# A change to a kernel

A Trainium2 kernel in raw Bass. Each change is traced through the code before it is run; then its result is given, and at the end why.

## The inputs

From the reference program:

~~~python
kernel_name = 'mk_recurrent_d1_jaxref_r8_101bc4'
_drawn_inputs = setup_inputs
def setup_inputs(seed: int=0):
    np.random.seed(seed)
    _w = jnp.asarray
    def _L0_attn_setup():
        import math
        import jax, jax.numpy as jnp
        import numpy as np
        B, N, D, H = (8, 128, 256, 16)
        d = D // H
        key = jax.random.key(seed)
        ks = jax.random.split(key, 4)
        scale = 1.0 / math.sqrt(D)
        x = jax.random.normal(ks[0], (B, N, D), dtype=jnp.float32)
        Wq = jax.random.normal(ks[1], (D, D), dtype=jnp.float32) * scale
        Wk = jax.random.normal(ks[2], (D, D), dtype=jnp.float32) * scale
        Wv = jax.random.normal(ks[3], (D, D), dtype=jnp.float32) * scale
        bq = jnp.zeros((D,), dtype=jnp.float32)
        bk = jnp.zeros((D,), dtype=jnp.float32)
        bv = jnp.zeros((D,), dtype=jnp.float32)
        return {'x': x, 'Wq': Wq, 'bq': bq, 'Wk': Wk, 'bk': bk, 'Wv': Wv, 'bv': bv}
    _L0_attn_in = _L0_attn_setup()
    def _L0_ffn_setup():
        import jax, jax.numpy as jnp
        import numpy as np
        E, H, I = (8, 256, 512)
        TOP_K = 1
        B, S = (1, 256)
        key = jax.random.key(seed)
        ks = jax.random.split(key, 7)
        std = 0.02
        return {'hidden_states': jax.random.normal(ks[0], (B, S, H), dtype=jnp.float32), 'router_w': jax.random.normal(ks[1], (E, H), dtype=jnp.float32) * std, 'gate_up_proj': jax.random.normal(ks[2], (E, H, 2 * I), dtype=jnp.float32) * std, 'down_proj': jax.random.normal(ks[3], (E, I, H), dtype=jnp.float32) * std, 'shared_gate_w': jax.random.normal(ks[4], (H, I), dtype=jnp.float32) * std, 'shared_up_w': jax.random.normal(ks[5], (H, I), dtype=jnp.float32) * std, 'shared_down_w': jax.random.normal(ks[6], (I, H), dtype=jnp.float32) * std}
    _L0_ffn_in = _L0_ffn_setup()
    _d = {'L0_attn_x': _L0_attn_in['x'], 'L0_attn_Wq': _L0_attn_in['Wq'], 'L0_attn_bq': _L0_attn_in['bq'], 'L0_attn_Wk': _L0_attn_in['Wk'], 'L0_attn_bk': _L0_attn_in['bk'], 'L0_attn_Wv': _L0_attn_in['Wv'], 'L0_attn_bv': _L0_attn_in['bv'], 'L0_ffn_router_w': _L0_ffn_in['router_w'], 'L0_ffn_gate_up_proj': _L0_ffn_in['gate_up_proj'], 'L0_ffn_down_proj': _L0_ffn_in['down_proj'], 'L0_ffn_shared_gate_w': _L0_ffn_in['shared_gate_w'], 'L0_ffn_shared_up_w': _L0_ffn_in['shared_up_w'], 'L0_ffn_shared_down_w': _L0_ffn_in['shared_down_w']}
    _x0 = _d['L0_attn_x']
    _d['L0_attn_x'] = jax.random.normal(jax.random.fold_in(jax.random.key(seed), 1), (16, 256, 256), dtype=_x0.dtype)
    del _x0
    return _d
def setup_inputs(seed=0):
    import zlib
    import numpy as np
    out = dict(_drawn_inputs(seed))
    spreads = {'L0_attn_bq': (0.0, 0.8), 'L0_attn_bk': (0.0, 0.8), 'L0_attn_bv': (0.0, 0.8)}
    factors = {'L0_attn_Wq': 8.0,
     'L0_attn_Wk': 8.0,
     'L0_attn_Wv': 8.0,
     'L0_ffn_router_w': 8.0,
     'L0_ffn_gate_up_proj': 8.0,
     'L0_ffn_down_proj': 8.0,
     'L0_ffn_shared_gate_w': 4.722,
     'L0_ffn_shared_up_w': 4.683,
     'L0_ffn_shared_down_w': 4.657}
    for name, (base, spread) in spreads.items():
        noise = np.random.default_rng([zlib.crc32(name.encode()), seed]).standard_normal(out[name].shape)
        drawn = base * np.exp(spread * noise) if base else spread * noise
        out[name] = jnp.asarray(drawn.astype(out[name].dtype))
    for name, factor in factors.items():
        out[name] = (out[name] * factor).astype(out[name].dtype)
    return out
~~~

## The kernel

This version passes the check below. Parts that the changes do not touch are left out, as marked.

~~~python
from contextlib import ExitStack
import concourse.bass as bass
from concourse import mybir
F32, F32R, I32 = mybir.dt.float32, mybir.dt.float32r, mybir.dt.int32
ACT = mybir.ActivationFunctionType
ALU = mybir.AluOpType
AX = mybir.AxisListType
P = 128
B, N, D, H = 16, 256, 256, 16
DH = D // H
T = B * N
TT = T // P
KD = D // P
E, F = 8, 512
KF = F // P
SLOTS = TT + E - 1
UH = 8
UNITS = B * H // UH
UW = UH * N
RING = 4
EPS = 1e-5
# ... lines 22 to 28 stand in the diff
        eng.wait_ge(sem, value)
def build(nc, x, wq, wk, wv, bq, bk, bv, rw, wgu, wdn, wsg, wsu, wsd, out):
    ctx = ExitStack()
    with ctx:
        at = [16512]
        def sb(name, shape, dt=F32):
            n = 4
            for k in shape[1:]:
                n *= k
            t = nc.alloc_sbuf_tensor_at(name, shape, dt, offset=at[0])
            at[0] += (n + 31) // 32 * 32
            assert at[0] <= SBUF_END, (name, at[0])
            return t
        def sem(name):
            return ctx.enter_context(nc.semaphore(name))
        xn_d = nc.dram_tensor("xn_d", [T, D], F32, kind="Internal").ap()
        xs_d = nc.dram_tensor("xs_d", [SLOTS * P, D], F32, kind="Internal").ap()
# ... lines 46 to 54 left out
        SG = late[:, 0:KD * 2 * F].rearrange("p (k f) -> p k f", k=KD)
        SD = late[:, KD * 2 * F:].rearrange("p (k f) -> p k f", k=KF)
        PT = late[:, 0:2048].rearrange("p (k c) -> p k c", k=2)
        xst = late[:, 2048:3072].rearrange("p (s j c) -> p s j c", s=2, j=2)
        wg_at = at[0]
        WG = sb("WG", [P, E, KD, 2 * F])
        WD = sb("WD", [P, E, KF, D])
# ... lines 62 to 70 stand in the diff
        var = sb("var", [P, TT])
        root = sb("root", [P, TT])
        rstd = sb("rstd", [P, TT])
        tmp = sb("tmp", [P, TT])
        lg = sb("lg", [P, TT, E])
        oh = sb("oh", [P, TT, E])
        em8 = sb("em8", [P, TT, E])
# ... lines 78 to 84 left out
        before = sb("before", [P, P])
# ... lines 86 to 93 left out
        QP = [sb(f"QP{w}", [P, UW], F32R) for w in range(RING)]
        KP = [sb(f"KP{w}", [P, UW], F32R) for w in range(RING)]
# ... lines 96 to 98 left out
        V = sb("V", [P, 2, 2, H, 2 * DH])
        WQKV = sb("WQKV", [P, 3, KD, D])
        RW = sb("RW", [P, KD, E])
# ... lines 102 to 121 left out
        o1 = sb("o1", [P, 2, D])
        ob = sb("ob", [P, 2, D])
        idx3 = sb("idx3", [P, 2], I32)
        ps = ctx.enter_context(nc.psum_tensor("ps", [P, 8, 512], F32))
        SA = [ps[:, 2 * a:2 * a + 2, :].rearrange("p b (h k) -> p (b h) k", k=N) for a in range(2)]
        ST, PV, MISC = 4, 6, 7
        x_in = [sem(f"x_in{c}") for c in range(4)]
# ... lines 129 to 135 stand in the diff
        pads_set = sem("pads_set")
        xst_in, xa_in = [sem(f"xst_in{p}") for p in range(2)], [sem(f"xa_in{p}") for p in range(2)]
        xt_ready, xt_copied = sem("xt_ready"), sem("xt_copied")
        qk_ready, qk_hi, qk_lo = sem("qk_ready"), sem("qk_hi"), sem("qk_lo")
        qk_out = [sem(f"qk_out{w}") for w in range(RING)]
        packed = [sem(f"packed{w}") for w in range(RING)]
        v_ready, v_copied = sem("v_ready"), sem("v_copied")
        s_ready, s_reduced = sem("s_ready"), sem("s_reduced")
        mt_ready, m_hi, m_lo = sem("mt_ready"), sem("m_hi"), sem("m_lo")
        m_in = [sem(f"m_in{w}") for w in range(RING)]
        st_ready, exp_done, pv_done, o_copied = sem("st_ready"), sem("exp_done"), sem("pv_done"), sem("o_copied")
        ot_ready, inv_done, normed, s_added, s_out = (sem("ot_ready"), sem("inv_done"), sem("normed"), sem("s_added"),
                                                      sem("s_out"))
        xr_ready, scattered = sem("xr_ready"), [sem(f"scattered{j}") for j in range(2)]
        wg_in, sh_in = sem("wg_in"), sem("sh_in")
        xin_in = [sem(f"xin_in{p}") for p in range(2)]
        xf_ready, xf_copied = sem("xf_ready"), sem("xf_copied")
        gate_ready, up_ready, silu_done, h_done = sem("gate_ready"), sem("up_ready"), sem("silu_done"), sem("h_done")
        ht_ready, ht_copied, y_ready, y_copied = sem("ht_ready"), sem("ht_copied"), sem("y_ready"), sem("y_copied")
        y_out = [sem(f"y_out{p}") for p in range(2)]
        idx_set = sem("idx_set")
        batches_sent, tiles_fetched = sem("batches_sent"), sem("tiles_fetched")
        r_in, fin_in = [sem(f"r_in{p}") for p in range(2)], [sem(f"fin_in{p}") for p in range(2)]
# ... lines 159 to 172 stand in the diff
        def exists(i, w, ahead):
            return not isinstance(i, int) or RING * i + w + ahead < UNITS
        def slot_use(i, w):
# ... lines 176 to 202 stand in the diff
            return (h, 0) if p else (h - 1, 1)
        def shared_use(h, p):
            return h - ((SLOTS + 1 - p) // 2 - 1)
        @block.sync
        def _(sp):
            xv = x.rearrange("(t p) c -> p t c", p=P)
            for c in range(4):
                sp.dma_start(x_all[:, 8 * c:8 * c + 8, :], xv[:, 8 * c:8 * c + 8, :]).then_inc(x_in[c], 16)
            for a, w in enumerate((wq, wk, wv)):
                sp.dma_start(WQKV[:, a, :, :], w.rearrange("(k p) c -> p k c", p=P)).then_inc(const_in, 16)
            sp.dma_start(RW[:, :, :], rw.rearrange("(k p) e -> p k e", p=P)).then_inc(const_in, 16)
# ... lines 214 to 228 stand in the diff
            def store_qk(i, w):
                s, _ = slot_use(i, w)
                sp.wait_ge(qk_hi, count(i, w, 1, 1))
                sp.wait_ge(qk_lo, count(i, w, 1, 1))
                sp.dma_start(qk_d[bass.ds(count(i, w), 1), :, :, :, :].rearrange("u a l p t -> p (u a l) t"),
                             stag[:, :, :, :].rearrange("p a l t -> p (a l) t").bitcast(F32)).then_inc(qk_out[s], 16)
# ... lines 235 to 247 left out
            def max_rows(i, w):
                s, _ = slot_use(i, w)
                sp.wait_ge(m_hi, count(i, w, 1, 1))
                sp.wait_ge(m_lo, count(i, w, 1, 1))
                for l in range(2):
                    sp.dma_start(QP[s][MROW + l:MROW + l + 1, :].bitcast(F32).rearrange("o (r q) -> o r q", q=P),
                                 mm[:, l, :].bitcast(F32)).then_inc(m_in[s], 16)
            for b in range(2):
# ... lines 256 to 273 stand in the diff
                    wait(sp, s_added, count(i, w, 1, 0))
                    if not (isinstance(i, int) and RING * i + w == 0):
# ... lines 276 to 283 stand in the diff
            def body(i):
# ... lines 285 to 309 stand in the diff
                    sp.dma_start(sl[:, p, :], s_d[bass.ds(row, P), :]).then_inc(fin_in[p], 16)
                    sp.dma_start(xl[:, p, :], x[bass.ds(row, P), :]).then_inc(fin_in[p], 16)
                if last == "routed":
                    sp.wait_ge(y_copied, q)
                    sp.dma_start(ys_d[bass.ds(q * P - P, P), :], yb[:, p1, :]).then_inc(y_out[p1], 16)
                if last == "shared":
                    sp.wait_ge(o_done, q - FIRST_SHARED)
                    sp.dma_start(out[bass.ds(q * P - (1 + FIRST_SHARED) * P, P), :], ob[:, p1, :])\
                      .then_inc(o_out[p1], 16)
            turn.engine = sp
            turns(turn)
            for p in range(2):
                sp.wait_ge(o_out[p], 16 * TT // 2)
# ... lines 323 to 329 stand in the diff
            g.iota(em8i[:, :, :], pattern=[[0, TT], [1, E]], base=-E, channel_multiplier=0).then_inc(pool_const, 1)
            g.iota(steps_i[:, :, :], pattern=[[0, E], [P, TT]], base=0, channel_multiplier=0).then_inc(pool_const, 1)
            g.iota(slot_i[:, :, :], pattern=[[1, SLOTS + 1], [0, E]], base=0, channel_multiplier=0)\
             .then_inc(pool_const, 1)
# ... lines 334 to 342 left out
            pool.wait_ge(pads_set, 2 * RING)
            g.memset(V[:, :, :, :, DH:DH + 1].rearrange("p a b h c -> p (a b h) c"), 1.0).then_inc(pads_set, 1)
            pool.wait_ge(pads_set, 2 * RING + 1)
            for w in range(RING):
# ... lines 347 to 357 stand in the diff
                for j in range(2):
                    wait(pool, scattered[j], b * 16)
                    g.tensor_copy(idx2[:, j:j + 1], dest[:, bass.ds(b * 2 + j, 1)]).then_inc(xr_ready, 1)
                    g.tensor_tensor(xr[:, j, :], xa[:, par, j, :],
                                    score[:, bass.ds(b * 2 + j, 1)].to_broadcast([P, D]), ALU.mult).then_inc(xr_ready, 1)
# ... lines 363 to 367 left out
            def add_xn(i, w):
                m, par = w % 2, (w // 2) % 2
                pool.wait_ge(normed, count(i, w, 1, 1))
                cols = slice(P * m, P * m + P)
                g.tensor_tensor(sst[:, :, cols], sst[:, :, cols], xa[:, par, :, cols], ALU.add).then_inc(s_added, 1)
            def body(i):
                for w in range(RING):
                    if w % 2 == 0:
# ... lines 376 to 384 stand in the diff
                        for k in range(2):
                            pool.wait_ge(y_out[k], 16 * ((SLOTS + 1 - k) // 2))
                    pool.wait_ge(y_copied, q - 1)
                    g.tensor_copy(idx3[:, p:p + 1], dest[:, bass.ds(q - FIRST_SHARED, 1)]).then_inc(idx_set, 1)
                    pool.wait_ge(idx_set, q - (FIRST_SHARED - 1))
                    pool.sem_inc(tiles_fetched, 1)
                    g.indirect_dma_start(out=rb[:, p, :], out_offset=None, in_=ys_d,
                                         in_offset=bass.IndirectOffsetOnAxis(ap=idx3[:, p:p + 1], axis=0))\
                     .then_inc(r_in[p], 16)
                if last == "shared":
                    use = shared_use(h1, p1)
                    pool.wait_ge(z_silu, q - FIRST_SHARED)
                    pool.wait_ge(fin_in[p1], use * 32)
                    g.tensor_tensor(o1[:, p1, :], gz[:, p1, :], sl[:, p1, :], ALU.mult).then_inc(gated, 1)
                    pool.wait_ge(gated, q - FIRST_SHARED)
                    wait(pool, o_out[p1], use * 16 - 16)
                    g.tensor_tensor(ob[:, p1, :], o1[:, p1, :], xl[:, p1, :], ALU.add).then_inc(o_done, 1)
            turn.engine = pool
            turns(turn)
        @block.scalar
        def _(act):
            a_ = nc.scalar
# ... lines 407 to 418 stand in the diff
                act.wait_ge(xt_ready, b + 1)
                a_.activation(xT[:, par, :, :].rearrange("p k c -> p (k c)"), ps[:, MISC, :], ACT.Copy)\
                  .then_inc(xt_copied, 1)
            def hi_parts(i, w):
                act.wait_ge(qk_ready, count(i, w, 1, 1))
                if not (isinstance(i, int) and RING * i + w == 0):
                    s, use = slot_use(i, w - 1) if w % RING else (RING - 1, i + w // RING)
                    act.wait_ge(qk_out[s], use * 16)
                for a in range(2):
                    ins = a_.activation(stag[:, a, 0, :], ps[:, MISC, a * N:(a + 1) * N], ACT.Identity,
                                        bias=bqk[:, a, w % 2:w % 2 + 1])
                ins.then_inc(qk_hi, 1)
            def max_hi(i, w):
# ... lines 432 to 435 left out
                a_.mul(mm[:, 0, :], ps[0:16, MISC, 0:P], -1.0).then_inc(m_hi, 1)
            act.wait_ge(const_in, 16 * 7)
            xt_copy(0, 0)
            hi_parts(0, 0)
            hi_parts(0, 1)
# ... lines 441 to 446 stand in the diff
                act.wait_ge(st_ready, count(i, w, 8, c + 1))
                if hp == 0:
                    wait(act, pv_done, count(i, w, 4, 2 * gr + kt - 1))
                a_.activation(PT[:, kt, hp * 512:hp * 512 + 512], ps[:, ST + c % 2, :], ACT.Exp,
                              scale=DH ** -0.5).then_inc(exp_done, 1)
            def o_copy(i, w, gr):
                act.wait_ge(pv_done, count(i, w, 4, 2 * gr + 2))
# ... lines 454 to 459 stand in the diff
                    max_hi(i, w + 1)
# ... lines 461 to 472 stand in the diff
                    step(i, w)
            pairs(act, body)
            def xf_copy(h, p):
                q = q_of(h, p)
                act.wait_ge(xf_ready, q + 1)
                wait(act, up_ready, q - 1)
# ... lines 479 to 485 stand in the diff
                    wait(act, h_done, q - 1)
                    a_.activation(sgb[:, p, :], ps[:, 2 * p, :], ACT.Silu).then_inc(silu_done, 1)
                if nxt:
                    xf_copy(*((h, 1) if p == 0 else (h + 1, 0)))
                if last == "shared":
                    act.wait_ge(y_copied, q)
                    a_.activation(gz[:, p1, :], yb[:, p1, :], ACT.Silu).then_inc(z_silu, 1)
# ... lines 493 to 495 left out
        def _(dve):
# ... lines 497 to 502 left out
            for c in range(4):
                dve.wait_ge(x_in[c], 16)
                for t in range(8 * c, 8 * c + 8):
                    ins = v.bn_stats(stats[:, t, :], x_all[:, t, :])
            chain(ins)
            for t in range(TT):
                ins = v.bn_aggr(mv[:, t, :], stats[:, t, :])
            chain(ins)
            v.tensor_copy(mean[:, :], mv[:, :, 0])
            v.tensor_scalar(var[:, :], mv[:, :, 1], EPS, None, ALU.add).then_inc(var_done, 1)
            dve.wait_ge(root_done, 1)
            chain(v.reciprocal(rstd[:, :], root[:, :]))
            chain(v.tensor_tensor(tmp[:, :], rstd[:, :], rstd[:, :], ALU.mult))
            chain(v.tensor_tensor(tmp[:, :], tmp[:, :], var[:, :], ALU.mult))
# ... lines 517 to 529 stand in the diff
            v.tensor_copy(slot_f[:, :, :], slot_i[:, :, :])
            dve.wait_ge(lg_ready, TT)
            chain(v.tensor_copy(lg[:, :, :].rearrange("p t e -> p (t e)"), ps[:, MISC, 0:TT * E]))
            chain(v.reduce_max(tmp[:, :], lg[:, :, :], AX.X))
# ... lines 534 to 546 left out
            for e in range(E):
                ins = v.tensor_tensor_scan(incl[:, :, e], lg[:, :, 0], cand[:, :, e], 0.0, ALU.mult, ALU.add)
# ... lines 549 to 568 left out
            def lo_parts(i, w):
                dve.wait_ge(qk_hi, count(i, w, 1, 1))
                for a in range(2):
                    ins = v.scalar_tensor_tensor(stag[:, a, 1, :], ps[:, MISC, a * N:(a + 1) * N],
                                                 bqk[:, a, w % 2:w % 2 + 1], stag[:, a, 0, :].bitcast(F32),
                                                 ALU.add, ALU.subtract)
                ins.then_inc(qk_lo, 1)
            def v_copy(n_done, par, j):
                dve.wait_ge(v_ready, n_done)
                v.tensor_tensor(V[:, par, j, :, 0:DH], ps[:, MISC, 0:D].rearrange("p (h d) -> p h d", d=DH),
                                bvb[:, :].rearrange("p (h d) -> p h d", d=DH), ALU.add).then_inc(v_copied, 1)
            def reduce_chunk(i, w, a):
                j, gr = a // 2, a % 2
                dve.wait_ge(s_ready, count(i, w, 4, a + 1))
                v.reduce_max(mx[:, w % 2, 4 * gr:4 * gr + 4, j], SA[a % 2], AX.X).then_inc(s_reduced, 1)
# ... lines 584 to 587 left out
            def norm(i, w):
# ... lines 589 to 596 left out
                for gr in range(2):
                    col = P * (w % 2) + 4 * DH * gr
                    ins = v.tensor_tensor(sst[:, :, col:col + 4 * DH].rearrange("p j (h d) -> p j h d", d=DH),
                                          o[:, gr, :, :, 0:DH], inv[:, gr, :, :, :].to_broadcast([P, 2, 4, DH]), ALU.mult)
                ins.then_inc(normed, 1)
            lo_parts(0, 0)
            lo_parts(0, 1)
            dve.wait_ge(pads_set, 3 * RING + 1)
            v_copy(1, 0, 0)
# ... lines 606 to 638 stand in the diff
                    wait(dve, y_ready, q - 2)
                    v.tensor_copy(hTs[:, p1, :, :].rearrange("p k c -> p (k c)"), ps[:, 4, :]).then_inc(ht_copied, 1)
                if kind:
                    dve.wait_ge(silu_done, q + 1)
                    dve.wait_ge(up_ready, q + 1)
                    wait(dve, ht_ready, q - 1)
# ... lines 645 to 661 left out
        def _(pe):
            mmul = nc.tensor.matmul
            pe.wait_ge(pool_const, 8)
            pe.wait_ge(const_in, 16 * 7)
            def transpose(dst, src):
# ... lines 667 to 692 stand in the diff
            mmul(ps[:, ST + 1, 0:TT * E], ones[:, :], hot, start=True, stop=True).then_inc(rank_ready, 1)
            pe.wait_ge(routed, 1)
            def xt(b, par, nth):
                pe.wait_ge(xst_in[par], nth * 16)
                for j in range(2):
                    for k in range(KD):
                        ins = transpose(ps[:, MISC, k * N + j * P:k * N + (j + 1) * P],
                                        xst[:, par, j, k * P:(k + 1) * P])
                ins.then_inc(xt_ready, 1)
            def qk(i, w, par):
                m = w % 2
                for a in range(2):
                    for k in range(KD):
                        ins = mmul(ps[:, MISC, a * N:(a + 1) * N], WQKV[:, a, k, m * P:(m + 1) * P], xT[:, par, k, :],
                                   start=(k == 0), stop=(k == KD - 1))
                ins.then_inc(qk_ready, 1)
            def v_tile(par, j):
                for k in range(KD):
                    ins = mmul(ps[:, MISC, 0:D], xT[:, par, k, j * P:(j + 1) * P], WQKV[:, 2, k, :],
                               start=(k == 0), stop=(k == KD - 1))
                ins.then_inc(v_ready, 1)
            def scores(i, w, a):
                s, use = slot_use(i, w)
                j, gr = a // 2, a % 2
                if a == 0:
                    pe.wait_ge(packed[s], use * 64)
                wait(pe, s_reduced, count(i, w, 4, a - 1))
                for h in range(4):
                    c = (4 * gr + h) * N
                    ins = mmul(SA[a % 2][:, h, :], QP[s][0:SPLIT_ROWS, c + j * P:c + (j + 1) * P],
                               KP[s][0:SPLIT_ROWS, c:c + N], start=True, stop=True)
                ins.then_inc(s_ready, 1)
# ... lines 725 to 727 left out
            def scores_t(i, w, c):
                s, use = slot_use(i, w)
                gr, kt, hp = c // 4, c // 2 % 2, c % 2
                if c == 0:
                    pe.wait_ge(m_in[s], use * 32)
                wait(pe, exp_done, count(i, w, 8, c - 1))
                for h in range(2):
                    col = (4 * gr + 2 * hp + h) * N
                    ins = mmul(ps[:, ST + c % 2, h * N:(h + 1) * N], KP[s][:, col + kt * P:col + (kt + 1) * P],
                               QP[s][:, col:col + N], start=True, stop=True)
                ins.then_inc(st_ready, 1)
            def weighted(i, w, gr, kt):
                pe.wait_ge(exp_done, count(i, w, 8, 4 * gr + 2 * kt + 2))
                if kt == 0:
                    wait(pe, o_copied, count(i, w, 2, gr))
                for h in range(4):
                    head = UH * (w % 2) + 4 * gr + h
                    ins = mmul(ps[32 * h:32 * h + 32, PV, 0:N], V[:, (w // 2) % 2, kt, head, :],
                               PT[:, kt, h * N:(h + 1) * N], start=(kt == 0), stop=(kt == 1),
                               tile_position=(0, 32 * h))
                ins.then_inc(pv_done, 1)
            def out_t(i, w):
                pe.wait_ge(o_copied, count(i, w, 2, 2))
                for gr in range(2):
                    for j in range(2):
                        c = (2 * gr + j) * P
                        ins = transpose(ps[:, MISC, c:c + P], OTs[:, gr, j * P:(j + 1) * P])
# ... lines 755 to 761 left out
            v_tile(0, 0)
            pe.wait_ge(v_copied, 1)
            v_tile(0, 1)
            pe.wait_ge(v_copied, 2)
            xt(1, 1, 1)
            pe.wait_ge(xt_copied, 2)
# ... lines 768 to 776 stand in the diff
            def step(i, w):
                m, par = w % 2, w // 2
                first = isinstance(i, int) and RING * i + w == 0
                ahead = exists(i, w, 2)
                if ahead:
# ... lines 782 to 797 stand in the diff
                        pe.wait_ge(m_lo, 1)
                    else:
                        pe.wait_ge(normed, count(i, w, 1, 0))
# ... lines 801 to 826 stand in the diff
            pairs(pe, body)
            pe.wait_ge(normed, UNITS - 1)
            out_t(PAIRS, -1)
            def xf(h, p):
                q = q_of(h, p)
                pe.wait_ge(xin_in[p], h * 16 + 16)
                wait(pe, xf_copied, q)
                for k in range(KD):
                    ins = transpose(ps[:, 5, k * P:(k + 1) * P], xin[:, p, k * P:(k + 1) * P])
                ins.then_inc(xf_ready, 1)
            pe.wait_ge(exp_done, 8 * UNITS)
            xf(0, 0)
# ... lines 839 to 845 stand in the diff
                        ws = SG[:, k, half * F:(half + 1) * F] if kind == "shared" else \
                            WG[:, bass.ds(e_now, 1), k, half * F:(half + 1) * F]
                        ins = mmul(ps[:, 2 * p + half, :], xTf[:, p, k, :], ws, start=(k == 0), stop=(k == KD - 1))
                    ins.then_inc(done, 1)
                if kind == "shared" and isinstance(q, int) and q == FIRST_SHARED:
                    pe.wait_ge(sh_in, 3 * 16)
# ... lines 852 to 857 left out
                if last:
                    pe.wait_ge(h_done, q)
                    wait(pe, ht_copied, q - 1)
                    for k in range(KF):
                        ins = transpose(ps[:, 4, k * P:(k + 1) * P], hb[:, p1, k * P:(k + 1) * P])
# ... lines 863 to 904 left out
~~~

## The check

Each version is built for the chip and then run in the instruction-level simulator with its race detector on. The run must end, and the outputs must be finite and agree with the reference within bounds. A version can fail by a data race, a semaphore race, a deadlock, NaN or inf, wrong values, a read of memory that it has not written, or a refusal by the build. The simulator fills memory that was never written with NaN and refuses most reads of bytes that still belong to an earlier tile. The race detector takes semaphore waits and drains, with what follows from them, as order. Queue order serves between TensorE's matmuls and transposes, except in the row-tile case below; on another engine it does not order a compute instruction's write after an earlier compute instruction's read, whatever the distance. It also counts as data races, when nothing orders them, two engines on one PSUM bank and 32-partition quadrant, reads included; two matmuls from different row tiles of one tiling mode into one bank and quadrant; and two Pool instructions in which different Q7 cores both read or both write the same 16 partitions, the cores being counted from each operand's start partition. A wait on an engine's compute instruction covers its earlier compute instructions. Most reads of SBUF or PSUM bytes last written under another tensor's name are refused, padding included.

## Change 1, to the kernel above

~~~diff
--- before.py
+++ after.py
@@ -22,7 +22,9 @@
 SPLIT_ROWS = 3 * DH
 MROW = 64
 PAIRS = B // 2
-ZT = 4
+ZT = 3
+AHEAD = 5
+GT = 8
 SBUF_END = 229344
 def wait(eng, sem, value):
     if not isinstance(value, int) or value > 0:
@@ -62,9 +64,9 @@
         stage_at = at[0]
         at[0] = wg_at
         x_all = sb("x_all", [P, TT, D])
-        xnr = sb("xnr", [P, 4, D])
+        xnr = sb("xnr", [P, GT, D])
         xT0 = sb("xT0", [P, 4, KD, P])
-        zero = sb("zero", [P, D])
+        zero = sb("zero", [P, ZT, D])
         stats = sb("stats", [P, TT, 6])
         mv = sb("mv", [P, TT, 2])
         mean = sb("mean", [P, TT])
@@ -129,7 +131,7 @@
         const_in = sem("const_in")
         zero_set, zero_out = sem("zero_set"), sem("zero_out")
         pool_const, link, var_done, root_done = sem("pool_const"), sem("link"), sem("var_done"), sem("root_done")
-        xn_ready, xn_out = sem("xn_ready"), sem("xn_out")
+        xn_ready, xn_out = sem("xn_ready"), [sem(f"xn_out{h}") for h in range(2)]
         tr_ready, tr_copied, lg_ready = sem("tr_ready"), sem("tr_copied"), sem("lg_ready")
         oh_ready, rank_ready, neg_max, exp_max, routed = (sem("oh_ready"), sem("rank_ready"), sem("neg_max"),
                                                           sem("exp_max"), sem("routed"))
@@ -159,14 +161,15 @@
         z_silu, gated, o_done = sem("z_silu"), sem("gated"), sem("o_done")
         o_out = [sem(f"o_out{p}") for p in range(2)]
         block = ctx.enter_context(nc.Block())
-        def tiles4(eng, body):
+        def groups(eng, body):
             body(0)
-            with eng.Fori(1, TT // 4) as i:
+            with eng.Fori(1, TT // GT) as i:
                 body(i)
         def pairs(eng, body):
             body(0)
-            with eng.Fori(1, PAIRS - 1) as i:
+            with eng.Fori(1, PAIRS - 2) as i:
                 body(i)
+            body(PAIRS - 2)
             body(PAIRS - 1)
         def count(i, w, per=1, extra=0):
             return i * (RING * per) + (w * per + extra)
@@ -176,27 +179,22 @@
             return w % RING, i + (w // RING + 1)
         FIRST_SHARED, TURNS = SLOTS, SLOTS + TT
         def turns(body):
-            def flat(q, kind, last, nxt):
-                body(q // 2, q % 2, kind, last, nxt)
-            R, S = "routed", "shared"
-            flat(0, R, None, R)
-            flat(1, R, R, R)
-            flat(2, R, R, R)
-            with body.engine.Fori(1, (SLOTS - 2) // 2) as i:
-                body(i, 1, R, R, R)
-                body(i + 1, 0, R, R, R)
-            for q in range(3 + 2 * ((SLOTS - 2) // 2 - 1), SLOTS - 1):
-                flat(q, R, R, R)
-            flat(SLOTS - 1, R, R, S)
-            flat(SLOTS, S, R, S)
-            flat(SLOTS + 1, S, S, S)
-            flat(SLOTS + 2, S, S, S)
-            h0 = (SLOTS + 3) // 2
-            with body.engine.Fori(h0, h0 + (TT - 4) // 2) as i:
-                body(i, 0, S, S, S)
-                body(i, 1, S, S, S)
-            flat(TURNS - 1, S, S, None)
-            flat(TURNS, None, S, None)
+            def kind(q):
+                return "routed" if 0 <= q < FIRST_SHARED else "shared" if FIRST_SHARED <= q < TURNS else None
+            def flat(q0, q1):
+                for q in range(q0, q1):
+                    body(q // 2, q % 2, kind(q), kind(q - 1), kind(q + 1), kind(q + 2))
+            def loop(q0, q1):
+                assert (q1 - q0) % 2 == 0
+                same = (kind(q0),) * 4
+                with body.engine.Fori(q0 // 2, q0 // 2 + (q1 - q0) // 2) as i:
+                    body(i, q0 % 2, *same)
+                    body(i + q0 % 2, 1 - q0 % 2, *same)
+            flat(0, 3)
+            loop(3, SLOTS - 2)
+            flat(SLOTS - 2, SLOTS + 4)
+            loop(SLOTS + 4, TURNS - 2)
+            flat(TURNS - 2, TURNS + 1)
         def q_of(h, p):
             return h * 2 + p
         def before_turn(h, p):
@@ -214,15 +212,15 @@
             for a, w in enumerate((bq, bk)):
                 sp.dma_start(bqk[:, a, :], w).then_inc(const_in, 16)
             sp.dma_start(bvb[:, :], bv.broadcast_to([P, D])).then_inc(const_in, 16)
-            sp.wait_ge(zero_set, 1)
-            for s in range(SLOTS):
-                sp.dma_start(xs_d[s * P:(s + 1) * P, :], zero[:, :]).then_inc(zero_out, 16)
             def store_xn(i):
-                sp.wait_ge(xn_ready, i * 4 + 4)
-                sp.dma_start(xn_d[bass.ds(i * (4 * P), 4 * P), :].rearrange("(t p) c -> p t c", p=P),
-                             xnr[:, :, :]).then_inc(xn_out, 16)
-            tiles4(sp, store_xn)
-            sp.wait_ge(xn_out, 16 * (TT // 4))
+                for hf in range(2):
+                    sp.wait_ge(xn_ready, i * GT + (hf + 1) * GT // 2)
+                    sp.dma_start(xn_d[bass.ds(i * (GT * P) + hf * P * GT // 2, P * GT // 2), :]
+                                 .rearrange("(t p) c -> p t c", p=P),
+                                 xnr[:, hf * GT // 2:(hf + 1) * GT // 2, :]).then_inc(xn_out[hf], 16)
+            groups(sp, store_xn)
+            for hf in range(2):
+                sp.wait_ge(xn_out[hf], 16 * (TT // GT))
             def rows(b, parity, dst, done):
                 sp.dma_start(dst[:, parity, :, :], xn_d[bass.ds(b * N, N), :].rearrange("(j p) c -> p j c", p=P))\
                   .then_inc(done[parity], 16)
@@ -256,18 +254,26 @@
                 rows(b, b, xst, xst_in)
             rows(0, 0, xa, xa_in)
             sp.wait_ge(pads_set, 2 * RING)
-            for w in range(RING):
+            sp.wait_ge(xt_ready, 1)
+            rows(2, 0, xst, xst_in)
+            for w in range(AHEAD):
                 store_qk(0, w)
                 if w < 3:
                     pack(0, w)
+                if w == 2:
+                    for s in range(SLOTS // ZT):
+                        sp.dma_start(xs_d[s * ZT * P:(s + 1) * ZT * P, :].rearrange("(t p) c -> p t c", p=P),
+                                     zero[:, :, :]).then_inc(zero_out, 16)
             max_rows(0, 0)
             def step(i, w):
                 m, b = w % 2, i * 2 + w // 2
-                if m == 0 and exists(i, w, 4):
-                    sp.wait_ge(xt_ready, b + 1)
-                    rows(b + 2, w // 2, xst, xst_in)
                 if exists(i, w, 3):
                     pack(i, w + 3)
+                if m == 0 and exists(i, w, 6):
+                    sp.wait_ge(xt_ready, b + 2)
+                    rows(b + 3, (w // 2 + 1) % 2, xst, xst_in)
+                if exists(i, w, 4) and not (isinstance(i, int) and RING * i + w == 0):
+                    store_qk(i, w + 4)
                 if exists(i, w, 1):
                     max_rows(i, w + 1)
                 if m == 0:
@@ -276,8 +282,6 @@
                         store_s(b - 1)
                     if exists(i, w, 2):
                         rows(b + 1, (w // 2 + 1) % 2, xa, xa_in)
-                if exists(i, w, 4):
-                    store_qk(i, w + 4)
             def store_s(b):
                 sp.dma_start(s_d[bass.ds(b * N, N), :].rearrange("(j p) c -> p j c", p=P), sst[:, :, :])\
                   .then_inc(s_out, 16)
@@ -285,25 +289,27 @@
                 for w in range(RING):
                     step(i, w)
             pairs(sp, body)
-            sp.wait_ge(s_added, UNITS)
-            store_s(B - 1)
-            sp.wait_ge(pv_done, 4 * UNITS)
-            for h, w in enumerate((wsg, wsu)):
-                sp.dma_start(SG[:, :, h * F:(h + 1) * F], w.rearrange("(k p) f -> p k f", p=P)).then_inc(sh_in, 16)
-            sp.dma_start(SD[:, :, :], wsd.rearrange("(k p) c -> p k c", p=P)).then_inc(sh_in, 16)
             for j in range(2):
                 sp.wait_ge(scattered[j], 16 * B)
-            sp.wait_ge(s_out, 16 * B)
             def load_in(h, p, kind):
                 row = q_of(h, p) * P if kind == "routed" else q_of(h, p) * P - FIRST_SHARED * P
                 src = xs_d if kind == "routed" else xn_d
                 sp.dma_start(xin[:, p, :], src[bass.ds(row, P), :]).then_inc(xin_in[p], 16)
+            sp.wait_ge(s_reduced, 4 * UNITS)
+            sp.wait_ge(pv_done, 4 * UNITS)
             load_in(0, 0, "routed")
-            def turn(h, p, kind, last, nxt):
+            load_in(0, 1, "routed")
+            sp.wait_ge(s_added, UNITS)
+            store_s(B - 1)
+            for h, w in enumerate((wsg, wsu)):
+                sp.dma_start(SG[:, :, h * F:(h + 1) * F], w.rearrange("(k p) f -> p k f", p=P)).then_inc(sh_in, 16)
+            sp.dma_start(SD[:, :, :], wsd.rearrange("(k p) c -> p k c", p=P)).then_inc(sh_in, 16)
+            sp.wait_ge(s_out, 16 * B)
+            def turn(h, p, kind, last, nxt, after):
                 q, (h1, p1) = q_of(h, p), before_turn(h, p)
-                if nxt:
-                    wait(sp, xf_ready, q)
-                    load_in(*((h, 1) if p == 0 else (h + 1, 0)), nxt)
+                if after:
+                    sp.wait_ge(xf_ready, q + 1)
+                    load_in(h + 1, p, after)
                 if kind == "shared":
                     row = q * P - FIRST_SHARED * P
                     wait(sp, o_done, q - (FIRST_SHARED + 1))
@@ -323,7 +329,7 @@
         @block.gpsimd
         def _(pool):
             g = nc.gpsimd
-            g.memset(zero[:, :], 0.0).then_inc(zero_set, 1)
+            g.memset(zero[:, :, :], 0.0).then_inc(zero_set, 1)
             g.memset(ident[:, :], 0.0).then_inc(pool_const, 1)
             g.memset(before[:, :], 1.0).then_inc(pool_const, 1)
             g.memset(ones[:, :], 1.0).then_inc(pool_const, 1)
@@ -347,11 +353,14 @@
                 g.memset(KP[w][MROW:MROW + 2, :].bitcast(F32), 1.0).then_inc(pads_set, 1)
             pool.wait_ge(pads_set, 3 * RING + 1)
             pool.wait_ge(routed, 1)
-            pool.wait_ge(xn_out, 16 * (TT // 4))
-            pool.wait_ge(zero_out, 16 * SLOTS)
-            for e in range(E):
-                pool.dma_start(WG[:, e, :, :], wgu[e].rearrange("(k p) f -> p k f", p=P)).then_inc(wg_in, 16)
-                pool.dma_start(WD[:, e, :, :], wdn[e].rearrange("(k p) c -> p k c", p=P)).then_inc(wg_in, 16)
+            for hf in range(2):
+                pool.wait_ge(xn_out[hf], 16 * (TT // GT))
+            pool.wait_ge(zero_out, 16 * SLOTS // ZT)
+            def load_expert(e):
+                pool.dma_start(WG[:, bass.ds(e, 1), :, :], wgu[bass.ds(e, 1)].rearrange("o (k p) f -> p (o k) f", p=P))\
+                    .then_inc(wg_in, 16)
+                pool.dma_start(WD[:, bass.ds(e, 1), :, :], wdn[bass.ds(e, 1)].rearrange("o (k p) c -> p (o k) c", p=P))\
+                    .then_inc(wg_in, 16)
             def scatter(i, w):
                 b, par = i * 2 + w // 2, (w // 2) % 2
                 pool.wait_ge(xa_in[par], i * 16 + 16)
@@ -376,9 +385,11 @@
                         scatter(i, w)
                     if not (isinstance(i, int) and i == 0 and w == 0):
                         add_xn(i, w - 1)
+                    if w == 1:
+                        load_expert(i)
             pairs(pool, body)
             add_xn(PAIRS, -1)
-            def turn(h, p, kind, last, nxt):
+            def turn(h, p, kind, last, nxt, after):
                 q, (h1, p1) = q_of(h, p), before_turn(h, p)
                 if kind == "shared":
                     if isinstance(q, int) and q == FIRST_SHARED:
@@ -407,12 +418,12 @@
             act.wait_ge(var_done, 1)
             a_.activation(root[:, :], var[:, :], ACT.Sqrt).then_inc(root_done, 1)
             def copy_t(i):
-                for j in range(4):
-                    act.wait_ge(tr_ready, i * 4 + j + 1)
-                    wait(act, lg_ready, i * 4 + j - 3)
-                    a_.activation(xT0[:, j, :, :].rearrange("p k c -> p (k c)"), ps[:, j, 0:N], ACT.Copy)\
+                for j in range(GT):
+                    act.wait_ge(tr_ready, i * GT + j + 1)
+                    wait(act, lg_ready, i * GT + j - 3)
+                    a_.activation(xT0[:, j % 4, :, :].rearrange("p k c -> p (k c)"), ps[:, j % 4, 0:N], ACT.Copy)\
                       .then_inc(tr_copied, 1)
-            tiles4(act, copy_t)
+            groups(act, copy_t)
             act.wait_ge(neg_max, 1)
             a_.activation(score[:, :], tmp[:, :], ACT.Exp, scale=-1.0).then_inc(exp_max, 1)
             def xt_copy(b, par):
@@ -441,6 +452,8 @@
             xt_copy(1, 1)
             hi_parts(0, 2)
             hi_parts(0, 3)
+            xt_copy(2, 0)
+            hi_parts(0, 4)
             max_hi(0, 0)
             def exps(i, w, c):
                 gr, kt, hp = c // 4, c // 2 % 2, c % 2
@@ -454,6 +467,8 @@
                 wait(act, ot_ready, count(i, w, 1, 0))
                 a_.activation(OTs[:, gr, :], ps[:, PV, 0:N], ACT.Copy).then_inc(o_copied, 1)
             def step(i, w):
+                if exists(i, w, 4) and not (isinstance(i, int) and RING * i + w == 0):
+                    hi_parts(i, w + 4)
                 for c in range(4):
                     exps(i, w, c)
                 if exists(i, w, 1):
@@ -461,12 +476,10 @@
                 exps(i, w, 4)
                 exps(i, w, 5)
                 o_copy(i, w, 0)
-                if w % 2 == 0 and exists(i, w, 4):
-                    xt_copy(i * 2 + (w // 2 + 2), w // 2)
                 exps(i, w, 6)
                 exps(i, w, 7)
-                if exists(i, w, 4):
-                    hi_parts(i, w + 4)
+                if w % 2 == 1 and exists(i, w, 5):
+                    xt_copy(i * 2 + (w // 2 + 3), (w // 2 + 1) % 2)
                 o_copy(i, w, 1)
             def body(i):
                 for w in range(RING):
@@ -479,7 +492,7 @@
                 a_.activation(xTf[:, p, :, :].rearrange("p k c -> p (k c)"), ps[:, 5, 0:D], ACT.Copy)\
                   .then_inc(xf_copied, 1)
             xf_copy(0, 0)
-            def turn(h, p, kind, last, nxt):
+            def turn(h, p, kind, last, nxt, after):
                 q, (h1, p1) = q_of(h, p), before_turn(h, p)
                 if kind:
                     act.wait_ge(gate_ready, q + 1)
@@ -517,13 +530,14 @@
             chain(v.tensor_scalar(tmp[:, :], tmp[:, :], -0.5, 1.5, ALU.mult, ALU.add))
             chain(v.tensor_tensor(rstd[:, :], rstd[:, :], tmp[:, :], ALU.mult))
             def normalise(i):
-                for j in range(4):
-                    wait(dve, tr_ready, i * 4 + j - 3)
-                    if j == 0:
-                        wait(dve, xn_out, i * 16)
-                    v.tensor_scalar(xnr[:, j, :], x_all[:, bass.ds(i * 4 + j, 1), :], mean[:, bass.ds(i * 4 + j, 1)],
-                                    rstd[:, bass.ds(i * 4 + j, 1)], ALU.subtract, ALU.mult).then_inc(xn_ready, 1)
-            tiles4(dve, normalise)
+                for j in range(GT):
+                    t = i * GT + j
+                    wait(dve, tr_ready, t - (GT - 1))
+                    if j % (GT // 2) == 0:
+                        wait(dve, xn_out[2 * j // GT], i * 16)
+                    v.tensor_scalar(xnr[:, j, :], x_all[:, bass.ds(t, 1), :], mean[:, bass.ds(t, 1)],
+                                    rstd[:, bass.ds(t, 1)], ALU.subtract, ALU.mult).then_inc(xn_ready, 1)
+            groups(dve, normalise)
             dve.wait_ge(pool_const, 8)
             v.tensor_copy(em8[:, :, :], em8i[:, :, :])
             v.tensor_copy(steps[:, :, :], steps_i[:, :, :])
@@ -606,33 +620,35 @@
             v_copy(2, 0, 1)
             lo_parts(0, 2)
             lo_parts(0, 3)
+            lo_parts(0, 4)
             for a in range(4):
                 reduce_chunk(0, 0, a)
             max_lo(0, 0)
             for a in range(4):
                 reduce_chunk(0, 1, a)
             def step(i, w):
-                if exists(i, w, 2):
+                first = isinstance(i, int) and RING * i + w == 0
+                ahead = exists(i, w, 2)
+                if ahead:
                     reduce_chunk(i, w + 2, 0)
-                if not (isinstance(i, int) and RING * i + w == 0):
+                if exists(i, w, 4) and not first:
+                    lo_parts(i, w + 4)
+                if ahead:
+                    reduce_chunk(i, w + 2, 1)
+                if not first:
                     norm(i, w - 1)
-                if exists(i, w, 2):
-                    reduce_chunk(i, w + 2, 1)
                 if exists(i, w, 1):
                     max_lo(i, w + 1)
-                if exists(i, w, 2):
+                if ahead:
                     reduce_chunk(i, w + 2, 2)
-                if exists(i, w, 4):
-                    lo_parts(i, w + 4)
-                if exists(i, w, 2):
+                    v_copy(count(i, w, 1, 3), (w // 2 + 1) % 2, w % 2)
                     reduce_chunk(i, w + 2, 3)
-                    v_copy(count(i, w, 1, 3), (w // 2 + 1) % 2, w % 2)
             def body(i):
                 for w in range(RING):
                     step(i, w)
             pairs(dve, body)
             norm(PAIRS, -1)
-            def turn(h, p, kind, last, nxt):
+            def turn(h, p, kind, last, nxt, after):
                 q, (h1, p1) = q_of(h, p), before_turn(h, p)
                 if last:
                     dve.wait_ge(ht_ready, q)
@@ -667,26 +683,25 @@
                 return nc.tensor.transpose(dst, src, ident[:, :])
             def logits(i):
                 def tr(j):
-                    pe.wait_ge(xn_ready, i * 4 + j + 1)
-                    wait(pe, tr_copied, i * 4 + j - 3)
+                    pe.wait_ge(xn_ready, i * GT + j + 1)
+                    wait(pe, tr_copied, i * GT + j - 3)
                     for k in range(KD):
-                        ins = transpose(ps[:, j, k * P:(k + 1) * P], xnr[:, j, k * P:(k + 1) * P])
+                        ins = transpose(ps[:, j % 4, k * P:(k + 1) * P], xnr[:, j, k * P:(k + 1) * P])
                     ins.then_inc(tr_ready, 1)
                 def lo(j):
-                    pe.wait_ge(tr_copied, i * 4 + j + 1)
+                    pe.wait_ge(tr_copied, i * GT + j + 1)
                     for k in range(KD):
-                        ins = mmul(ps[:, MISC, bass.ds((i * 4 + j) * E, E)], xT0[:, j, k, :], RW[:, k, :],
+                        ins = mmul(ps[:, MISC, bass.ds((i * GT + j) * E, E)], xT0[:, j % 4, k, :], RW[:, k, :],
                                    start=(k == 0), stop=(k == KD - 1))
                     ins.then_inc(lg_ready, 1)
                 tr(0)
                 tr(1)
-                lo(0)
-                tr(2)
-                lo(1)
-                tr(3)
-                lo(2)
-                lo(3)
-            tiles4(pe, logits)
+                for j in range(2, GT):
+                    tr(j)
+                    lo(j - 2)
+                lo(GT - 2)
+                lo(GT - 1)
+            groups(pe, logits)
             pe.wait_ge(oh_ready, 1)
             hot = oh[:, :, :].rearrange("p t e -> p (t e)")
             mmul(ps[:, ST, 0:TT * E], before[:, :], hot, start=True, stop=True)
@@ -768,9 +783,13 @@
             qk(0, 2, 1)
             pe.wait_ge(qk_lo, 3)
             qk(0, 3, 1)
+            pe.wait_ge(qk_lo, 4)
+            xt(2, 0, 2)
+            pe.wait_ge(xt_copied, 3)
+            qk(0, 4, 0)
             for a in range(4):
                 scores(0, 0, a)
-            pe.wait_ge(qk_lo, 4)
+            pe.wait_ge(qk_lo, 5)
             max_t(0, 0)
             for a in range(4):
                 scores(0, 1, a)
@@ -782,16 +801,18 @@
                     scores(i, w + 2, 0)
                 scores_t(i, w, 0)
                 scores_t(i, w, 1)
+                if ahead:
+                    scores(i, w + 2, 1)
+                scores_t(i, w, 2)
+                scores_t(i, w, 3)
                 if not first:
-                    if exists(i, w, 1):
+                    if exists(i, w, 4):
+                        pe.wait_ge(qk_lo, count(i, w, 1, 5))
+                    elif exists(i, w, 1):
                         pe.wait_ge(v_copied, count(i, w, 1, 2))
                     else:
                         pe.wait_ge(m_lo, count(i, w, 1, 1))
                     out_t(i, w - 1)
-                scores_t(i, w, 2)
-                scores_t(i, w, 3)
-                if ahead:
-                    scores(i, w + 2, 1)
                 weighted(i, w, 0, 0)
                 if exists(i, w, 1):
                     if first:
@@ -801,26 +822,26 @@
                     max_t(i, w + 1)
                 scores_t(i, w, 4)
                 scores_t(i, w, 5)
+                if ahead:
+                    scores(i, w + 2, 2)
                 weighted(i, w, 0, 1)
                 if ahead:
-                    scores(i, w + 2, 2)
-                if exists(i, w, 1):
                     pe.wait_ge(m_lo, count(i, w, 1, 2))
-                if m == 0 and exists(i, w, 4):
-                    xt(None, par, i + 2)
+                    v_tile(1 - par, m)
                 scores_t(i, w, 6)
                 scores_t(i, w, 7)
-                weighted(i, w, 1, 0)
-                if exists(i, w, 4):
-                    if m == 0:
-                        pe.wait_ge(xt_copied, i * 2 + (par + 3))
-                    qk(i, w + 4, par)
                 if ahead:
                     scores(i, w + 2, 3)
-                    if exists(i, w, 4):
-                        pe.wait_ge(qk_lo, count(i, w, 1, 5))
-                    v_tile(1 - par, m)
+                weighted(i, w, 1, 0)
+                if exists(i, w, 5):
+                    pe.wait_ge(v_copied, count(i, w, 1, 3))
+                    if m == 1:
+                        xt(None, 1 - par, i + 2 + par)
                 weighted(i, w, 1, 1)
+                if exists(i, w, 5):
+                    if m == 1:
+                        pe.wait_ge(xt_copied, i * 2 + (par + 4))
+                    qk(i, w + 5, par if m == 0 else 1 - par)
             def body(i):
                 for w in range(RING):
                     step(i, w)
@@ -839,7 +860,7 @@
             pe.wait_ge(wg_in, 2 * 16 * E)
             pe.wait_ge(s_reduced, 4 * UNITS)
             pe.wait_ge(normed, UNITS)
-            def turn(h, p, kind, last, nxt):
+            def turn(h, p, kind, last, nxt, after):
                 q, (h1, p1) = q_of(h, p), before_turn(h, p)
                 def gate_up(half, done):
                     for k in range(KD):
~~~

### Trace

1. Hunks in order.
 - Constants: `ZT = 3`, `AHEAD`, `GT = 8`. `xnr` grows to 8 tiles, `zero` to 3. `xn_out` becomes two semaphores.
 - `groups` replaces `tiles4`; `pairs` peels PAIRS-2; `turns` is rebuilt with a sixth argument `after`.
 - SP: the `zero_set` wait is gone, xn stores go by halves, an early `rows(2, 0, xst)` and `store_qk(0, 4)` appear, zero stores move, the step is reordered, and `load_in` runs two tiles ahead and before `s_added`.
 - Pool: expert loads go inside the loop.
 - ACT/DVE/PE: router loops of 8; `hi_parts`/`lo_parts` now at the start of a step; `xt` and `qk` one unit earlier; the uses of MISC (bank 7) are reordered.

2. Space: x_all 32 KiB, xnr 8, xT0 4, zero 3, plus small tiles, stand over WG+WD (64+32 KiB). The growth is 6 KiB, far below the 96 KiB they overlay.

3. Router loop. Fori(1, 4) plus body(0) gives 4 trips, 32 tiles. DVE tile t waits `tr_ready` t-7, so tile t-8 of slot j has been read by PE. At j=0 and j=4 it waits `xn_out[0]` and `xn_out[1]` >= 16i, since 2*4//8 = 1. SP waits xn_ready 8i+4 and 8i+8 and stores 512 rows at 1024i and 1024i+512. Final value: 64 each. PE `tr(j)` writes bank j%4 after tr_copied >= t-3, so tile t-4 is copied out. ACT rewrites xT0[j%4] after lg_ready >= t-3. PE order is tr0, tr1, tr2, lo0, ..., tr7, lo5, lo6, lo7. tr(4) needs copy 0, which needs nothing later, so there is no cycle.

4. Is the zero memset ordered before SP's DMA now that its wait is gone? `store_qk(0, 0)` waits qk_hi, ACT waits qk_ready, and PE waited `pool_const` 8, whose increments sit on Pool instructions after the memset of `zero`. The order holds. 39/3 = 13 DMAs bring zero_out to 208, and Pool waits 16*39//3 = 208 before any scatter and before WG overwrites `zero`. Pool issues its pads before that wait, so SP, PE and DVE can reach the zero stores.

5. Expert loads: i = 0, 1..5, 6, 7 covers eight experts, and wg_in ends at 256 as PE waits. Both sides hold equal elements ([P,1,2,1024] against [P,2,1024]); `max_rows` already copies [16,128] into [1,16,128], so differing ranks are accepted there. They issue later than before, after the same `routed`, `xn_out` and `zero_out` waits.

6. Loop bounds: in Fori(1, 6) the largest test is 4*5+3+6 = 29 < 32, so the register form's "True" is right. Bodies 6 and 7 test exactly.

7. MISC on PE at unit n: out_t(n-1), max_t(n+1), v_tile, xt (odd), qk(n+5). Before out_t: qk_lo >= n+5, which is unit n+4, issued at the end of step n-1. For n = 28..30, step n-1 had no qk; its last use was v_tile, and v_copied >= n+2 matches. For n = 31 the last use is max_t(31): m_lo >= 32. Before max_t: normed >= n. Before v_tile: m_lo >= n+2. Before xt or qk: v_copied >= n+3 (2 from the prologue, one per step). Between xt and qk: xt_copied, 4 at n=1 and 5 at n=3. Every reader is closed.

8. Indices: n=0 runs qk(5) from xT[0], batch 2. n=1: xt batch 3 into parity 1, nth 2, then qk(6). n=2: qk(7) parity 1. n=3: batch 4, parity 0, nth 3. ACT's `xt_copy` gives batches 3 and 4 with parities 1 and 0. At n=25 batch 15; at n=27 `exists(…, 5)` is false. Is xT[0] overwritten while batch 2's v_tile needs it? Those run at n=2 and n=3, ahead of the n=3 xt on PE, whose xt_ready gates the copy. SP's rows(b+3) waits xt_ready >= b+2, so the previous batch in that xst half has been read.

9. Deadlock, order per step. ACT: hi(n+4), exps 0-3, max_hi, exps 4-5, o_copy 0, exps 6-7, xt_copy, o_copy 1. DVE: reduce 0, lo(n+4), reduce 1, norm, max_lo, reduce 2, v_copy, reduce 3. PE: scores 0, st 0-1, scores 1, st 2-3, out_t, weighted, max_t, st 4-5, scores 2, weighted, v_tile, st 6-7, scores 3, weighted, xt, weighted, qk. lo(n+4) needs reduce 0 (scores 0, earlier on PE); norm follows reduce 1 (scores 1, ahead of out_t); scores 3 needs reduce 1; xt_copy needs exps 6-7 first, and weighted(1,1) gives o_copy 1. hi(n+4) needs store_qk(n+3) from SP step n-1, whose qk_lo came at DVE step n-1. No cycle in the printed waits.

10. Prologue: PE waits qk_lo 4, xt(2,0,2) on xst_in[0] >= 32, xt_copied 3, qk(0,4,0), then qk_lo 5 before max_t. ACT and DVE match. `hi_parts(0, 4)` waits qk_out[3] >= 16, which store_qk(0,3) gives before store_qk(0,4). The zero stores in between do not block.

11. `mx` is double buffered: reduce(n+2) overwrites unit n's half after s_ready, issued behind max_t(n) on PE. V[1-par] is rewritten after v_ready, behind the last weighted of the older batch. PT reuse follows pv_done as before.

12. Turns: q 0-2 flat; Fori(1, 18) covers 3..36; flat 37..42; Fori(21, 34) covers 43..68; flat 69..71. At 36, kind(38) is routed; at 68, kind(70) is shared. Loads: turn q waits xf_ready >= q+1, then fills slot p with q+2; xin_in reaches h*16+16 for each use.

13. Is the early `load_in` safe? It waits scattered, s_reduced 128 and pv_done 128. Among what may not yet have ended are the last o_copy, out_t(31), norm(30), norm(31) and the last two adds, touching OTs, inv, sst and xa. Where `xin` and `xTf` lie is in left-out lines, so an overlap with those cannot be excluded, nor is one shown. If they lie over QP/KP, pv_done closes it, being later on PE than every scores read. xf(0,0) writes bank 5 after exp_done 256, while norm reads bank 7. SG/SD still wait for pv_done, after the last xst and PT reads.

14. Weighing: the counts, banks and orders of the printed code close. The riskiest new access is SP's write of `xin` ahead of `s_added`, held by `sp.wait_ge(pv_done, 4 * UNITS)`; next is qk(n+5) in MISC, closed by `pe.wait_ge(qk_lo, count(i, w, 1, 5))`. The forecast is a pass, with the unseen placement of `xin` as the remaining doubt.

Verdict before the run: it passes the check (chance of passing: 80 in 100).

### Result

The version passed the check.

## Why change 1 passed

A near version deadlocked:

~~~text
DeadlockException: Deadlock detected!
simulate(): machine quiescent with 6 timeline(s) still parked — deadlock:
  Core 0: ACT waits for PE, PE waits for ACT.
  The program has branches, so an instruction said to be still to come may never run.
  Core 0: ACT is stuck at I-2047 (EventSemaphore, just before kernel.py:499): gate_ready (Sem169) is 68 and must be >= 70. PE I-5542 (Matmult, kernel.py:868) would add 1, but comes 2 instructions after I-5540, where PE is stuck; 1 more instruction would add to it.
[cut]
~~~

From that version to this one:

~~~diff
--- before.py
+++ after.py
@@ -186,4 +186,5 @@
                     body(q // 2, q % 2, kind(q), kind(q - 1), kind(q + 1), kind(q + 2))
             def loop(q0, q1):
+                assert (q1 - q0) % 2 == 0
                 same = (kind(q0),) * 4
                 with body.engine.Fori(q0 // 2, q0 // 2 + (q1 - q0) // 2) as i:
@@ -192,6 +193,6 @@
             flat(0, 3)
             loop(3, SLOTS - 2)
-            flat(SLOTS - 2, SLOTS + 3)
-            loop(SLOTS + 3, TURNS - 2)
+            flat(SLOTS - 2, SLOTS + 4)
+            loop(SLOTS + 4, TURNS - 2)
             flat(TURNS - 2, TURNS + 1)
         def q_of(h, p):
~~~

The easiest place to break is the rebuilt `turns`, where every engine must run the turns 0 to 70 exactly once, with turn 71 finishing the last. With SLOTS = 39 and TURNS = 71, `flat(SLOTS - 2, SLOTS + 4)` runs 37 to 42. `loop(SLOTS + 4, TURNS - 2)` then spans 43 to 69, which is 26 turns: `Fori(21, 34)` runs 43 to 68, and `flat` finishes 69 to 71.

The near version used `loop(SLOTS + 3, TURNS - 2)`, which is 27 turns from 42. `(q1 - q0) // 2` floors to 13 trips, so 42 to 67 run and turn 68 is skipped on every engine.

The message fits. After turns 0 to 67, `gate_ready` is 68, while ACT in turn 69 waits `gate_ready, q + 1` = 70. PE is stuck at I-5540, two instructions before I-5542 would add 1. It waits for ACT, likely for the `xf_copied` of tile 69, which the missing turn 68 would have issued; PE's wait there is left out.

The rule comes from the code: the loop body does two turns a trip, while waits count turns absolutely. `assert (q1 - q0) % 2 == 0` now refuses an odd span, and the new bounds make both spans even (34 and 26).

On a chip. No chip run of this version is shown, and a pass in the simulator leaves that open.

The trace in hindsight. The forecast was right. Step 12 decided it by listing 3..36, 37..42, 43..68 and 69..71 with no gap, though it did not name the odd span as the risk.

Step 6 is false in "the largest test is 4*5+3+6 = 29": the distance 6 is tested only for even `w`, so the largest is 4*5+2+6 = 28, also reached by 4*5+3+5. The conclusion stands.

Step 13 left the placement of `xin` and `xTf` open in left-out lines; the pass shows no refused read and no race there in the simulator. Step 9 spoke only of printed waits; the completed run settles that no deadlock occurs.

To carry over. When a loop is rewritten to do two turns a trip with floored bounds, work out each span's parity and list the turns covered, since waits that count turns absolutely hang on one skipped turn.
